# A change to a kernel

A Trainium2 kernel in raw Bass. Each change is traced through the code before it is run; then its result is given, and at the end why.

## The inputs

From the reference program:

~~~python
kernel_name = 'mk_decoder_preln_d4_seqx_r8_a0a6e4'
~~~

The reference program's inputs, by name, type and shape:

~~~text
x: float32 [16, 128, 128]
ctx_1024: float32 [16, 128, 128]
fside_SxS2_0: float32 [128, 128]
L0_attn_W_attn: float32 [128, 384]
L0_attn_W_proj: float32 [128, 128]
L0_xattn_ifgate_w: float32 [16, 384]
L0_xattn_ifgate_b: float32 [16]
L0_xattn_outnorm_w: float32 [128]
L0_ffn_w_gate: float32 [128, 8]
L0_ffn_w_noise: float32 [128, 8]
L0_ffn_Wd: float32 [8, 128, 64]
L0_ffn_bd: float32 [8, 64]
L0_ffn_Wu: float32 [8, 64, 128]
L0_ffn_bu: float32 [8, 128]
L1_attn_rotation_params: float32 [16, 8]
L1_attn_entangle_params: float32 [16, 8]
L1_xattn_ln_g: float32 [128]
L1_xattn_ln_b: float32 [128]
L1_xattn_cln_g: float32 [128]
L1_xattn_cln_b: float32 [128]
L1_xattn_Wq: float32 [128, 1024]
L1_xattn_Wkv: float32 [128, 128]
L1_xattn_Wo: float32 [1024, 128]
L1_xattn_Wff1: float32 [128, 1024]
L1_xattn_Wff2: float32 [512, 128]
L1_ffn_W1: float32 [512, 128]
L1_ffn_b1: float32 [512]
L1_ffn_W2: float32 [128, 512]
L1_ffn_b2: float32 [128]
L1_ffn_scale: float32 []
L2_attn_W_in: float32 [128, 512]
L2_attn_conv_w: float32 [256, 1, 4]
L2_attn_conv_b: float32 [256]
L2_attn_W_x: float32 [256, 96]
L2_attn_W_dt: float32 [64, 256]
L2_attn_b_dt: float32 [256]
L2_attn_A_log: float32 [256, 16]
L2_attn_D_param: float32 [256]
L2_attn_W_out: float32 [256, 128]
L2_xattn_W_q: float32 [128, 1024]
L2_xattn_W_k: float32 [128, 1024]
L2_xattn_W_v: float32 [128, 1024]
L2_xattn_W_out: float32 [1024, 128]
L2_xattn_b_out: float32 [128]
L2_ffn_w_gate: float32 [352, 128]
L2_ffn_w_up: float32 [352, 128]
L2_ffn_w_down: float32 [128, 352]
L3_attn_Wq: float32 [128, 512]
L3_attn_bq: float32 [512]
L3_attn_Wk: float32 [128, 512]
L3_attn_bk: float32 [512]
L3_attn_Wv: float32 [128, 512]
L3_attn_bv: float32 [512]
L3_attn_Wo: float32 [512, 128]
L3_attn_bo: float32 [128]
L3_attn_alpha: float32 [8, 64]
L3_attn_aug_param: float32 [1, 8, 64]
L3_attn_ln_scale: float32 [128]
L3_attn_ln_bias: float32 [128]
L3_xattn_w: float32 [1, 1, 128]
L3_xattn_u: float32 [1, 1, 128]
L3_ffn_gate_w: float32 [14, 128]
L3_ffn_w1: float32 [14, 128, 256]
L3_ffn_b1: float32 [14, 256]
L3_ffn_w2: float32 [14, 256, 128]
L3_ffn_b2: float32 [14, 128]
~~~

## The kernel

This version passes the check below. Parts that the changes do not touch are left out, as marked.

~~~python
from contextlib import ExitStack
import numpy as np
import concourse.bass as bass
from concourse import mybir
from concourse.alu_op_type import AluOpType as ALU
F32 = mybir.dt.float32
BF16 = mybir.dt.bfloat16
U32 = mybir.dt.uint32
I32 = mybir.dt.int32
ACT = mybir.ActivationFunctionType
AX = mybir.AxisListType
P = 128
NB = 16
D = 128
QUAD = 4
NQ = NB // QUAD
TOK = NB * P
QT = QUAD * P
FP4 = 16
# ... lines 20 to 53 left out
def after(eng, sem, value):
    if whole(value) and value <= 0:
        return
    eng.wait_ge(sem, value)
# ... lines 58 to 70 left out
        self.nc, self.G, self.tag, self.stack, self.sems = nc, G, tag, ExitStack(), []
# ... lines 72 to 77 left out
    def sb(self, name, shape, dt=F32):
        return self.stack.enter_context(self.nc.sbuf_tensor(f"{self.tag}_{name}", shape, dt))
# ... lines 80 to 105 left out
def row_stats(nc, s, src, eps, twice=False):
# ... lines 107 to 118 left out
        link = Link(dve, own, (HALF + 6) * half)
# ... lines 120 to 142 left out
        link = Link(pool, own_pool, 5 * half)
# ... lines 144 to 150 left out
def variances(nc, dve, own, done, G, bs, eps, twice, link=None):
    st, both, apart, spread = (G.st[:, bs], *(G.spread[:, n, bs] for n in range(3)))
    link = link or Link(dve, own)
# ... lines 154 to 168 left out
    link = Link(pool, own)
# ... lines 170 to 178 left out
    def __init__(self, nc, G, s, first=NB - QUAD, twice=False, eps=1e-5):
        self.nc, self.G, self.first, self.twice, self.eps = nc, G, first, twice, eps
        self.seen, self.own, self.own_pool = s.sem("ahead_seen"), s.sem("ahead_own"), s.sem("ahead_own_pool")
        self.ready, self.scaled = s.sem("ahead_ready"), s.sem("ahead_scaled")
        self.applied = 0
        G.begun = self
# ... lines 185 to 208 left out
        self.nc, self.G, self.first, self.applied, self.twice, self.eps = nc, G, begun.first, begun.applied, begun.twice, begun.eps
        self.own, self.own_pool, self.ready, self.scaled = (s.sem(n) for n in ("rest_own", "rest_own_pool", "rest_ready", "rest_scaled"))
# ... lines 211 to 232 left out
    def __init__(self, nc, G, s, weights, banks, gT=None, bT=None):
        self.nc, self.G, self.weights, self.banks, self.gT, self.bT = nc, G, weights, banks, gT, bT
        self.spent, G.spent = G.spent, []
        for handle in G.cleared:
            nc.release_semaphore(handle)
        G.cleared = []
        begun, G.begun = G.begun, None
# ... lines 240 to 246 left out
        nc, G = self.nc, self.G
# ... lines 248 to 254 left out
        nc, G = self.nc, self.G
# ... lines 256 to 263 left out
def layernorm(nc, G, tag, weights, src=None, outT=None, eps=1e-5, gT=None, bT=None, also=None, also_act=None,
              also_pool=None, also_pe=None, fetch=None, more=(), twice=False):
# ... lines 266 to 268 left out
        src, begun, G.begun = (lambda b: G.x[:, b, :]), G.begun, None
    first, G.started = not G.started, True
    spent, G.spent = G.spent, []
    for handle in G.cleared:
        nc.release_semaphore(handle)
    G.cleared = []
# ... lines 275 to 358 left out
def wide_attention(nc, G, cfg, gT=None, bT=None):
    U, DV, HALF = 2, 64, 4
# ... lines 361 to 365 left out
    with Scope(nc, G, cfg.tag) as s:
        S_BANKS, T_BANKS, O_BANK, RING = ((0, 1), (2, 3), 4, (5, 6, 7)) if own else ((0, 1, 2, 3), (4,), 5, (6, 7))
        lead = Lead(nc, G, s, cfg.tag, (2, 3, O_BANK, O_BANK), gT, bT)
        q_sb = s.sb("q", [P, 2, 8, P])
# ... lines 370 to 399 left out
        for D in range(STEPS + 3):
# ... lines 401 to 423 left out
            def project(name, b):
                bank = ring(name, b)
                wait_taken(pe, place[name, b] - len(RING))
                if name[0] == "q":
                    lead.wait(pe, b)
                if name == "kv":
                    nc.tensor.matmul(bank[:, 0:P], cfg.w["k"], cfg.kvT[:, b, :], start=True, stop=True)
                    mm = nc.tensor.matmul(bank[:, P:P + DV], cfg.kvT[:, b, :], cfg.w["v"], start=True, stop=True)
                elif name[0] == "v":
                    c0 = 512 * int(name[1])
                    mm = nc.tensor.matmul(bank, cfg.kvT[:, b, :], cfg.w["v"][:, c0:c0 + 512], start=True, stop=True)
                else:
                    tokens = G.xnT if name[0] == "q" else cfg.kvT
                    c0 = 4 * int(name[1])
                    for c in range(4):
                        mm = nc.tensor.matmul(bank[:, c * P:(c + 1) * P], cfg.w[name[0]][:, (c0 + c) * P:(c0 + c + 1) * P],
                                              tokens[:, b, :], start=True, stop=True)
                mm.then_inc(p_made, 1)
# ... lines 442 to 488 left out
                nc.tensor.matmul(S_of(0, 1)[:, 0:P], G.c["ones_row"], cfg.b_out, start=True, stop=True).then_inc(b_made, 1)
# ... lines 490 to 672 left out
def narrow_attention(nc, G, tag, w=None, q_scale=None):
    H, DH, U, VP = 16, 8, 2, 32
# ... lines 675 to 682 left out
        q_sb = s.sb("q", [P, 2, P])
# ... lines 684 to 701 left out
        O_BANK, X_BANK = 6, 7
# ... lines 703 to 712 left out
            def project(b):
                after(pe, p_taken, b)
                after(pe, added, b - 4)
                tokens = G.xnT[:, b, :]
                nc.tensor.matmul(G.ps[:, X_BANK, Q], w["wq"], tokens, start=True, stop=True)
                nc.tensor.matmul(G.ps[:, X_BANK, K], w["wk"], tokens, start=True, stop=True)
                nc.tensor.matmul(G.ps[:, X_BANK, V], tokens, w["wv"], start=True, stop=True).then_inc(p_made, 1)
# ... lines 720 to 763 left out
                        mm = nc.tensor.matmul(G.ps[:, X_BANK, E], oT[:, b % 2, i, :], w["wo"][:, i * P:(i + 1) * P],
                                              start=i == 0, stop=i == 3, skip_group_check=True)
# ... lines 766 to 928 left out
        self.nc, self.G, self.w = nc, G, G.w["l3_rwkv"]
# ... lines 930 to 944 left out
        nc, G = self.nc, self.G
# ... lines 946 to 951 left out
        quad = slice(t // 4 * QUAD, (t // 4 + 1) * QUAD)
# ... lines 953 to 961 left out
        link = Link(pool, self.zeroed)
# ... lines 963 to 968 left out
        nc, G = self.nc, self.G
# ... lines 970 to 999 left out
    def scan(self, dve, q, n, half):
        data, step = ((self.ekv, 1), (self.ek, 1), (self.ekv, -1), (self.ek, -1))[n]
        flat = lambda a: a.rearrange("p b t -> p (b t)")
        dve.wait_ge(self.ekv_set, q + 1)
        mine = slice(2 * half, 2 * half + 2)
        tiles = slice(q * QUAD + 2 * half, q * QUAD + 2 * half + 2)
        self.nc.vector.tensor_tensor_scan(flat(self.scans[n][:, mine, :])[:, ::step], flat(self.keep[:])[:, ::step],
                                          flat(data[:, tiles, :])[:, ::step], 0.0, ALU.mult, ALU.add).then_inc(self.scanned, 1)
# ... lines 1008 to 1013 left out
        quad = slice(q * QUAD, (q + 1) * QUAD)
# ... lines 1015 to 1017 left out
        quad = slice(q * QUAD, (q + 1) * QUAD)
# ... lines 1019 to 1038 left out
    CH = 4
    LAST = NQ - 1
    OUT = 4, 5
    with Scope(nc, G, "swiglu") as s:
        gate = s.sb("gate", [P, 2, QT])
        hidden = s.sb("hidden", [P, 2, CH, QT])
        made, gated, multiplied, out_made, added = (s.sem(n) for n in ("made", "gated", "multiplied", "out_made", "added"))
# ... lines 1046 to 1117 left out
    CH = ROWS = 4
# ... lines 1119 to 1127 left out
        placed, biased, prepared, near_set, even_set, rows_made, rows_set, h_made, gelued, z_made, z_set, out_made, added = (
            s.sem(n) for n in ("placed", "biased", "prepared", "near_set", "even_set", "rows_made", "rows_set", "h_made", "gelued",
                               "z_made", "z_set", "out_made", "added"))
# ... lines 1131 to 1239 left out
                nc.vector.tensor_scalar(even[:], even_ps, w["scale"], None, ALU.mult).then_inc(even_set, 1)
# ... lines 1241 to 1248 left out
                nc.vector.tensor_scalar(z[:], z_ps, w["scale"], None, ALU.mult).then_inc(z_set, 1)
# ... lines 1250 to 1312 left out
def top_two(nc, dve, own, G, logits, top8, work, gates, n, nb=NB, link=None):
    link = link or Link(dve, own)
# ... lines 1315 to 1334 left out
def l0_moe(nc, G):
    w = G.w["l0_moe"]
    E, CH = 8, 4
    layernorm(nc, G, "l0_moe", "l0_moe")
    with Scope(nc, G, "l0_moe") as s:
# ... lines 1340 to 1348 left out
        gated = s.sb("gated", [P, 2, CH, QT])
# ... lines 1350 to 1354 left out
        C_BANK = (1, 2, 3, 1)
# ... lines 1356 to 1463 left out
def l0_mlstm(nc, G):
    w = G.w["l0_mlstm"]
    H, DH, CAP, EPS = 8, 16, 15.0, 5e-5
# ... lines 1467 to 1470 left out
    with Scope(nc, G, "l0_mlstm") as s:
# ... lines 1472 to 1492 left out
        hid, square = s.sb("hid", [P, 4, 2, H, DH]), s.sb("square", [P, 2, H, DH])
# ... lines 1494 to 1527 left out
        E_BANK, S_BANK, O_BANK, R_BANK, G_BANK = (0, 1), (2, 3, 4, 5), 6, 7, (6, 7)
        block = s.block()
        @block.tensor
        def _(pe):
# ... lines 1532 to 1569 left out
            def exponents(b):
# ... lines 1571 to 1575 left out
                for part in range(2):
# ... lines 1577 to 1579 left out
                    heads = G.rows3_bf[:, j * H + 4 * part:j * H + 4 * part + 4]
# ... lines 1581 to 1616 left out
        def _(act):
            for n, gate in enumerate((gate_f, gate_i)):
                act.wait_ge(gates_made, n + 1)
                nc.scalar.activation(gate[:], G.ps[:, G_BANK[1 - n], 0:P], ACT.Tanh, bias=bias15[:, 1 - n:2 - n],
                                     scale=1.0 / CAP).then_inc(gates_set, 1)
# ... lines 1622 to 1768 left out
def l2_mamba(nc, G):
# ... lines 1770 to 1774 left out
    LAST = NQ * NS - 1
# ... lines 1776 to 1780 left out
    with Scope(nc, G, "l2_mamba") as s:
# ... lines 1782 to 1812 left out
        B_BANK, C_BANK, DA_BANK, SUM_BANK, X_BANK = 0, 1, (2, 3), (4, 5), (6, 7)
# ... lines 1814 to 1820 left out
        def _(pe):
# ... lines 1822 to 1844 left out
            def x_step(q):
# ... lines 1846 to 1849 left out
            def take_high(q, n):
                pe.wait_ge(high_set, 2 * q + n + 1)
                nc.tensor.matmul(G.ps[0:3 * M, BC_BANK, :], minus[:, n, :], high[:, n, :], start=False, stop=n == 1,
                                 skip_group_check=True).then_inc(high_taken, 1)
# ... lines 1854 to 1959 left out
        def _(act):
# ... lines 1961 to 1991 left out
            def decay(t, half):
# ... lines 1993 to 1995 left out
                nc.scalar.activation(bank4(DA_BANK[half])[:, :, 1:], th[:, q % 2, half, :, 1:], ACT.Exp,
                                     scale=a_scale[:, half, n:n + 1], bias=a_bias[:, half, n:n + 1]).then_inc((dA0_set, dA1_set)[half], 1)
# ... lines 1998 to 2050 left out
        def _(dve):
# ... lines 2052 to 2080 left out
            def scan(t, half):
                if half == 0:
                    dve.wait_ge(dBx0_set, t + 1)
                elif both_on_dve(t):
                    dve.wait_ge(dBx1_dve, dve_fed(t + 1))
                else:
                    dve.wait_ge(dBx1_pool, pool_fed(t + 1))
                dve.wait_ge((dA0_set, dA1_set)[half], t + 1)
                after(dve, (hc0_set, hc1_set)[half], t - 1)
                nc.vector.tensor_tensor_scan(flat(h[:, t % 2, half, :, :]), G.ps[:, DA_BANK[half], :],
                                             flat(dBx[:, t % 2, half, :, :]), 0.0, ALU.mult, ALU.add)\
                  .then_inc((h0_set, h1_set)[half], 1)
            def gated(q):
# ... lines 2094 to 2193 left out
def fp4(nc, link, src, out, work, small, done):
    n = src.shape[1]
    v = nc.vector
    scaled, step = (w[:, 0:n * FP4] for w in work)
    scale, inverse = (m[:, 0:n] for m in small)
    blocks = lambda a: a.rearrange("p (n k) -> p n k", k=FP4)
    link(v.tensor_reduce(scale, src, AX.X, ALU.max, apply_absolute_value=True))
# ... lines 2201 to 2207 left out
    v.tensor_tensor(out, blocks(scaled), along(scale, [P, n, FP4]), ALU.mult).then_inc(done, 1)
def l2_ffn_and_l3(nc, G):
    wf, w, we = G.w["l2_ffn"], G.w["l3_attn"], G.w["l3_moe"]
    I, IC = 352, [(0, 128), (128, 128), (256, 96)]
    H, DH, CH = 8, 64, 4
    E, EC = 14, 2
    LAST = NQ - 1
    with Scope(nc, G, "l23") as s:
        lead = Lead(nc, G, s, "l2_ffn", ())
        old = G.pack["l2_xattn"]
        hid = old[:, 0:QUAD * I].rearrange("p (b i) -> p b i", b=QUAD)
        h_scaled, h_step = old[:, QUAD * I:2 * QUAD * I], old[:, 2 * QUAD * I:3 * QUAD * I]
        gate = G.ctx1_flat[:, 0:2 * I].rearrange("p (n i) -> p n i", n=2)
        hidT = G.ctx1_flat[:, 2 * I:2 * I + 6 * P].rearrange("p (n c t) -> p n c t", n=2, c=3)
        xq = G.ctx1_flat[:, 2 * I + 6 * P:2 * I + 6 * P + QT]
# ... lines 2223 to 2229 stand in the diff
        fresh_bv = s.sb("fresh_bv", [P, CH])
        keep = s.sb("keep", [P, CH, QUAD, P])
        q_sb = s.sb("q", [P, CH, QT])
        qk = s.sb("qk", [P, CH, QT])
        s_row = s.sb("s_row", [H, QT])
        top = s.sb("top", [P, QUAD])
        probs = s.sb("probs", [P, QUAD, H])
        probsT = s.sb("probsT", [P, QT])
        sel_e = full(G, "const", "sel_e")
# ... lines 2239 to 2245 stand in the diff
        small = s.sb("small", [P, 6, QUAD])
        both, apart, spread, mean, ve, rs = (small[:, n, :] for n in range(6))
# ... lines 2248 to 2256 left out
        (x_evened, x_rounded, x_turned, x_copied, gu_made, gated, h_made, h_evened, h_rounded, h_turned, h_copied, f_made,
         f_added, rows_turned, w_turned, w_copied) = (s.sem(n) for n in (
# ... lines 2259 to 2263 left out
        (own, blank, dec_set, q_made, q_set, qk_set, s_made, s_copied, s_turned, shifted, exped, p_set, p_turned, p_copied,
         v_made, p_made, v_set, fed_set, aug_set, prod_set, o_set, out_made, out_copied, keep_set, var_ready, rstd, applied, added) = (s.sem(n) for n in (
             "own", "blank", "dec_set", "q_made", "q_set", "qk_set", "s_made", "s_copied", "s_turned", "shifted", "exped", "p_set",
             "p_turned", "p_copied", "v_made", "p_made", "v_set", "fed_set", "aug_set", "prod_set", "o_set", "out_made",
             "out_copied", "keep_set", "var_ready", "rstd", "applied", "added"))
# ... lines 2269 to 2271 left out
        (m_turned, m_copied, rated, less_max, e_exped, gates_set, gates_turned, gates_copied, h1_made, gelued, y_made, summed,
         bias_made, biased, clipped, finished, stored) = (s.sem(n) for n in (
             "m_turned", "m_copied", "rated", "less_max", "e_exped", "gates_set", "gates_turned", "gates_copied", "h1_made",
# ... lines 2275 to 2281 stand in the diff
        blocks = lambda a: a.rearrange("p (n k) -> p n k", k=FP4)
        wgT, wuT = (G.pack["l2_mamba"][:, n * I:(n + 1) * I] for n in range(2))
        wdT = G.pack["l2_mamba"][:, 2 * I:2 * I + 3 * D].rearrange("p (c d) -> p c d", c=3)
# ... lines 2285 to 2292 left out
        def _(pe):
# ... lines 2294 to 2301 left out
            def turn_wkv():
                for q in range(NQ):
                    for j in range(QUAD):
                        mm = nc.tensor.transpose(G.ps[:, q, j * P:(j + 1) * P], G.wkv[:, q * QUAD + j, :], G.c["ident"])
# ... lines 2306 to 2321 stand in the diff
                for c, (lo, rows) in enumerate(IC):
                    mm = nc.tensor.transpose(G.ps[0:rows, HT_BANK[j % 2], c * P:(c + 1) * P], hid[:, j, lo:lo + rows], G.c["ident"])
                mm.then_inc(h_turned, 1)
            def down(f):
                turn_hidden(f, 0)
                for j in range(QUAD):
                    if j + 1 < QUAD:
                        turn_hidden(f, j + 1)
                    pe.wait_ge(h_copied, QUAD * f + j + 1)
                    for c, (lo, rows) in enumerate(IC):
                        mm = nc.tensor.matmul(G.ps[:, F_BANK, j * P:(j + 1) * P], hidT[0:rows, j % 2, c, :], wdT[0:rows, c, :], start=c == 0,
                                              stop=c == 2)
# ... lines 2334 to 2344 stand in the diff
                pe.wait_ge(t_normed0, 2 * (q + 1))
                pe.wait_ge(t_normed1, 2 * (q + 1))
                after(pe, v_set, CH * q)
                for j in range(QUAD):
                    mm = nc.tensor.transpose(G.ps[:, N_BANK, j * P:(j + 1) * P], G.xn[:, q * QUAD + j, :], G.c["ident"])
                mm.then_inc(t_turned, 1)
            def queries_keys(q):
# ... lines 2352 to 2380 stand in the diff
                mm.then_inc(p_turned, 1)
                pe.wait_ge(p_copied, q + 1)
# ... lines 2383 to 2392 stand in the diff
                for j in range(QUAD):
                    mm = nc.tensor.transpose(G.ps[:, M_BANK, j * P:(j + 1) * P], G.xn[:, q * QUAD + j, :], G.c["ident"])
# ... lines 2395 to 2399 left out
                    mm = nc.tensor.matmul(G.ps[:, B_BANK, j * E:(j + 1) * E], G.xnT[:, q * QUAD + j, :], we["gate"], start=True, stop=True)
# ... lines 2401 to 2423 left out
            def second(q, e):
                pe.wait_ge(gelued, E * q + e + 1)
                after(pe, summed, QUAD * (E * q + e - 1))
                if (q, e) == (0, 1):
                    pe.wait_ge(out_copied, NQ)
# ... lines 2429 to 2437 left out
            pe.wait_ge(G.loaded["l3_attn"], 16)
            turn_x(0)
# ... lines 2440 to 2453 stand in the diff
            turn_tokens(0)
            pe.wait_ge(G.loaded["l3_moe"], 16)
            rate(0)
            first(0, 0)
            for j in range(QUAD):
                project(LAST, j)
# ... lines 2460 to 2477 left out
        def _(act):
            def take_x(f):
                act.wait_ge(x_turned, f + 1)
                after(act, gu_made, QUAD * f)
                nc.scalar.copy(xqT[:], G.ps[:, X_BANK, :]).then_inc(x_copied, 1)
# ... lines 2483 to 2489 stand in the diff
                    act.wait_ge(h_turned, QUAD * f + j + 1)
                    after(act, f_made, QUAD * f + j - 1)
                    nc.scalar.copy(hidT[:, j % 2, 0:2, :].rearrange("p c t -> p (c t)"), G.ps[:, bank, 0:2 * P])
                    nc.scalar.copy(hidT[0:96, j % 2, 2, :], G.ps[0:96, bank, 2 * P:3 * P]).then_inc(h_copied, 1)
            def take_attended(q):
                act.wait_ge(t_turned, q + 1)
                nc.scalar.copy(G.xnT[:, quad(q), :], heads4(G.ps[:, N_BANK, :])).then_inc(t_copied, 1)
            def take_q(q):
                for c in range(CH):
                    act.wait_ge(q_made, CH * q + c + 1)
                    after(act, o_set, CH * q)
                    nc.scalar.activation(q_sb[:, c, :], G.ps[:, Q_BANK[c % 2], :], ACT.Identity, bias=w["bq"][:, c:c + 1])\
                      .then_inc(q_set, 1)
            def take_out(q):
                act.wait_ge(out_made, q + 1)
                after(act, added, q - 1)
                nc.scalar.copy(out[:, q % 2, :, :], heads4(G.ps[:, O_BANK, :])).then_inc(out_copied, 1)
            def receptance(q):
                act.wait_ge(shift_set, q + 1)
                after(act, r_added, q)
                for j in range(QUAD):
                    b = q * QUAD + j
# ... lines 2512 to 2519 stand in the diff
                nc.scalar.copy(probsT[0:H, :], G.ps[0:H, T_BANK, :]).then_inc(p_copied, 1)
# ... lines 2521 to 2535 stand in the diff
            def exponentials(q):
# ... lines 2537 to 2550 left out
            nc.scalar.activation(decay[:], w["alpha"], ACT.Sigmoid).then_inc(dec_set, 1)
            act.wait_ge(w_turned, 1)
            nc.scalar.copy(wgT, G.ps[:, 4, 0:I])
            nc.scalar.copy(wuT, G.ps[:, 5, 0:I])
# ... lines 2555 to 2559 left out
            take_x(0)
# ... lines 2561 to 2576 stand in the diff
            for q in range(NQ):
                for e in range(E):
# ... lines 2579 to 2581 left out
                        exponentials(0)
# ... lines 2583 to 2588 stand in the diff
                    if e == E - 1 and q < LAST:
                        exponentials(q + 1)
        @block.vector
        def _(dve):
            link = Link(dve, own)
            def constants():
# ... lines 2595 to 2599 left out
                link.catch()
# ... lines 2601 to 2617 stand in the diff
                nc.vector.tensor_tensor(out_, blocks(scaled), along(scale, [P, scale.shape[1], FP4]), ALU.mult).then_inc(done, 1)
# ... lines 2619 to 2634 stand in the diff
                nc.vector.tensor_tensor(G.x[:, quad(f), :], G.x[:, quad(f), :], heads4(G.ps[:, F_BANK, :]), ALU.add).then_inc(f_added, 1)
                dve.wait_ge(f_added, f + 1)
                spreads(f, t_ready)
# ... lines 2638 to 2641 left out
            def stats(q):
                dve.wait_ge(out_copied, q + 1)
# ... lines 2644 to 2665 left out
                spreads(q, r_ready)
# ... lines 2667 to 2677 stand in the diff
                link(nc.vector.tensor_reduce(top[:], by_head, AX.X, ALU.max))
                nc.vector.tensor_tensor(probs[:], by_head, along(top[:], [P, QUAD, H]), ALU.subtract).then_inc(shifted, 1)
            def shares(q):
                dve.wait_ge(exped, q + 1)
                link(nc.vector.tensor_reduce(top[:], probs[:], AX.X, ALU.add))
                link(nc.vector.reciprocal(top[:], top[:]))
                nc.vector.tensor_tensor(probs[:], probs[:], along(top[:], [P, QUAD, H]), ALU.mult).then_inc(p_set, 1)
            def scan(q, c):
                slot, n = c % 2, CH * q + c + 1
                dve.wait_ge(v_set, n)
                dve.wait_ge(p_made, n)
                nc.vector.tensor_tensor(fed[:, slot, :], v_sb[:, slot, :], G.ps[:, P_BANK[slot], :], ALU.mult).then_inc(fed_set, 1)
                dve.wait_ge(fed_set, n)
                after(dve, o_set, n - 2)
                link(nc.vector.tensor_tensor_scan(state[:, slot, :], keep[:, c, :, :].rearrange("p b t -> p (b t)"),
                                                  fed[:, slot, :], 0.0, ALU.mult, ALU.add))
                nc.vector.tensor_tensor(state[:, slot, :], state[:, slot, :], q_sb[:, c, :], ALU.mult).then_inc(prod_set, 1)
# ... lines 2695 to 2712 left out
            def gather(q, e):
                dve.wait_ge(y_made, E * q + e + 1)
                after(dve, summed, QUAD * (E * q + e))
                for j in range(QUAD):
                    b = q * QUAD + j
                    nc.vector.scalar_tensor_tensor(G.xn[:, b, :], G.ps[:, Y_BANK[e % 2], j * P:(j + 1) * P], gates[:, j, e:e + 1],
                                                   G.xn[:, b, :], ALU.mult, ALU.add).then_inc(summed, 1)
            def take_biases(q, e):
                dve.wait_ge(summed, QUAD * (E * q + e + 1))
                dve.wait_ge(bias_made, q + 1)
                nc.vector.tensor_tensor(G.xn[:, quad(q), :], G.xn[:, quad(q), :], heads4(G.ps[:, B_BANK, :]), ALU.add).then_inc(biased, 1)
                dve.wait_ge(biased, q + 1)
            def close(q):
                dve.wait_ge(summed, QUAD * E * (q + 1))
                nc.vector.tensor_scalar(G.xn[:, quad(q), :], G.xn[:, quad(q), :], 100.0, -100.0, ALU.min, ALU.max).then_inc(clipped, 1)
                dve.wait_ge(clipped, q + 1)
                nc.vector.tensor_tensor(G.x[:, quad(q), :], G.x[:, quad(q), :], G.xn[:, quad(q), :], ALU.add).then_inc(finished, 1)
            lead.rest.early(dve, nc.vector, 0)
            round_x(0)
            scale_up(blocks(xq), x_scaled[:], x_scale[:], x_evened, 0, x_rounded)
# ... lines 2733 to 2735 left out
            round_x(1)
# ... lines 2737 to 2779 stand in the diff
                for e in range(E):
# ... lines 2781 to 2799 left out
        def _(pool):
            link = Link(pool, pool_own)
            def scale_x_up(f):
                pool.wait_ge(x_evened, f + 1)
                after(pool, x_turned, f)
                nc.gpsimd.tensor_tensor(blocks(xq), blocks(x_scaled[:]), along(x_scale[:], [P, QT // FP4, FP4]), ALU.mult)\
                  .then_inc(x_rounded, 1)
            def scale_hidden_up(f):
                pool.wait_ge(h_evened, f + 1)
                nc.gpsimd.tensor_tensor(blocks(old[:, 0:QUAD * I]), blocks(h_scaled), along(h_scale[:], [P, QUAD * I // FP4, FP4]), ALU.mult)\
                  .then_inc(h_rounded, 1)
            def attended_normals(q):
                pool.wait_ge(t_ready, q + 1)
                scales(nc, pool, None, t_scaled, G, quad(q), 1e-5, False)
                pool.wait_ge(t_scaled, q + 1)
                for b in range(NB)[quad(q)][2:4]:
                    normal(nc.gpsimd, G, b).then_inc(t_normed1, 1)
            def add_aug(q, c):
# ... lines 2818 to 2824 stand in the diff
            def add_out(q):
                mine, row = out[:, q % 2, :, :], lambda a: a.unsqueeze(1).broadcast_to([P, QUAD, D])
# ... lines 2827 to 2830 left out
            def shifts(q):
                mine = shift[:, quad(q)]
                pool.wait_ge(r_ready, q + 1)
                scales(nc, pool, None, r_scaled, G, quad(q), 1e-5, False)
                pool.wait_ge(r_scaled, q + 1)
                link(nc.gpsimd.tensor_tensor(mine, G.mean[:, quad(q)], G.rs[:, quad(q)], ALU.mult))
                nc.gpsimd.tensor_scalar(mine, mine, -1.0, None, ALU.mult).then_inc(shift_set, 1)
            def receive(q):
                pool.wait_ge(r_set, q + 1)
                link(nc.gpsimd.tensor_tensor(r[:], r[:], G.wkv_rows[:, quad(q), :], ALU.mult))
                nc.gpsimd.tensor_tensor(G.x[:, quad(q), :], G.x[:, quad(q), :], r[:], ALU.add).then_inc(r_added, 1)
# ... lines 2842 to 2852 left out
            scale_x_up(1)
# ... lines 2854 to 2878 stand in the diff
            received_normals(LAST - 1)
            receive(LAST)
            received_normals(LAST)
def load(nc, G, aps):
    @G.first.sync
    def _(sp):
# ... lines 2885 to 2918 left out
        G = State()
        def sb(name, shape, dt=F32):
            return stack.enter_context(nc.sbuf_tensor(name, shape, dt))
        G.x = sb("x", [P, NB, D])
        G.xn = sb("xn", [P, NB, D])
        G.xnT = sb("xnT", [P, NB, P])
        G.ctxT = sb("ctxT", [P, NB, P])
        G.ctx1_flat = sb("ctx1", [P, NB * 8 * 17 + 16])
        G.ctx1 = G.ctx1_flat[:, 0:NB * 8 * 17].rearrange("p (b k) -> p b k", b=NB)
        G.odd_at = G.ctx1_flat[:, 0:TOK]
        G.wkv = sb("wkv", [P, NB, P])
        G.wkv_rows = G.ctxT
        G.aps, G.out = aps, out
        G.st = sb("st", [P, NB, 2, 3])
        G.spread = sb("spread", [P, 3, NB])
        G.mean, G.rs, G.rs2, G.var, G.neg_half = (sb(name, [P, NB]) for name in ("mean", "rs", "rs2", "var", "neg_half"))
        G.ones = sb("ones", [P, 512])
        G.ident_bf = sb("ident_bf", [P, P], BF16)
        G.rows3_bf = sb("rows3_bf", [P, 32], BF16)
        G.mask_qk_bf = sb("mask_qk_bf", [P, P], BF16)
        G.mask_kq_bf = sb("mask_kq_bf", [P, P], BF16)
# ... lines 2940 to 2953 left out
        G.c = G.w["const"]
        G.c["ones_row"] = G.ones[0:1, 0:P]
        G.ps = stack.enter_context(nc.psum_tensor("ps", [P, 8, 512], F32))
# ... lines 2957 to 2963 left out
def constants():
# ... lines 2965 to 2971 left out
    heads = np.repeat(np.eye(16), 8, axis=0)
# ... lines 2973 to 2996 left out
def laid_out(a):
# ... lines 2998 to 3007 left out
    L["l1_xattn"] = dict(ln_g=by_feature(a["L1_xattn_ln_g"]), ln_b=by_feature(a["L1_xattn_ln_b"]),
                         cln_g=by_feature(a["L1_xattn_cln_g"]), cln_b=by_feature(a["L1_xattn_cln_b"]),
                         wq=heads_of_64(a["L1_xattn_Wq"]), wkk=np.tile(wkv[:, :64], (1, 2)), wv=wkv[:, 64:],
                         wo=rows_of_64(a["L1_xattn_Wo"]), wff1=a["L1_xattn_Wff1"], wff2=by_rows(a["L1_xattn_Wff2"]))
# ... lines 3012 to 3019 left out
    L["l2_xattn"] = dict(wq=heads_of_64(a["L2_xattn_W_q"]), wk=heads_of_64(a["L2_xattn_W_k"]), wv=a["L2_xattn_W_v"],
                         wo=rows_of_64(a["L2_xattn_W_out"]), b_out=a["L2_xattn_b_out"][None, :], bias=a["fside_SxS2_0"])
    rows352 = lambda m: by_rows(np.concatenate([m, np.zeros((384 - 352, D), m.dtype)]))
    L["l2_ffn"] = dict(wg=rows352(a["L2_ffn_w_gate"]), wu=rows352(a["L2_ffn_w_up"]), wd=a["L2_ffn_w_down"])
    heads = np.zeros((P, 4, 8))
# ... lines 3025 to 3027 left out
    L["l3_attn"] = dict(wq=a["L3_attn_Wq"], wk=a["L3_attn_Wk"], wv=a["L3_attn_Wv"], bq=b("bq"), bk=b("bk"), bv=b("bv"),
                        wo=by_rows(a["L3_attn_Wo"]), bo=a["L3_attn_bo"][None, :], alpha=b("alpha"), aug=b("aug_param"),
# ... lines 3030 to 3061 left out
~~~

## The check

Each version is built for the chip and then run in the instruction-level simulator with its race detector on. The run must end, and the outputs must be finite and agree with the reference within bounds. A version can fail by a data race, a semaphore race, a deadlock, NaN or inf, wrong values, a read of memory that it has not written, or a refusal by the build. The simulator fills memory that was never written with NaN and refuses most reads of bytes that still belong to an earlier tile.

## Change 1, to the kernel above

~~~diff
--- before.py
+++ after.py
@@ -2223,7 +2223,8 @@
         hidden = G.wkv[:].rearrange("p b t -> p (b t)").rearrange("p (n c t) -> p n c t", n=2, c=EC)
         h_scale, h_inverse = (s.sb(n, [P, QUAD * I // FP4]) for n in ("h_scale", "h_inverse"))
         x_scale, x_inverse = (s.sb(n, [P, QT // FP4]) for n in ("x_scale", "x_inverse"))
-        x_scaled, x_step = (s.sb(n, [P, QT]) for n in ("x_scaled", "x_step"))
+        x_scaled = s.sb("x_scaled", [P, QT])
+        x_step = h_step[:, 0:QT]
         xqT = s.sb("xqT", [P, QT])
         decay = s.sb("decay", [P, CH])
         fresh = s.sb("fresh", [P, CH])
@@ -2239,7 +2240,7 @@
         v_sb = s.sb("v", [P, 2, QT])
         fed = s.sb("fed", [P, 2, QT])
         state = s.sb("state", [P, 2, QT])
-        aug = s.sb("aug", [P, 2, QT])
+        aug = s.sb("aug", [P, CH, QT])
         o = s.sb("o", [P, CH, QT])
         out = s.sb("out", [P, 2, QUAD, D])
         st = s.sb("st", [P, QUAD, 2, 3])
@@ -2275,7 +2276,7 @@
              "gelued", "y_made", "summed", "bias_made", "biased", "clipped", "finished", "stored"))
         G.stored = True
         Q_BANK, K_BANK, S_BANK, T_BANK, V_BANK, P_BANK, O_BANK = (0, 1), (2, 3), 4, 4, (0, 1), (2, 3), 4
-        G_BANK, U_BANK, X_BANK, F_BANK, HT_BANK, N_BANK = 5, 6, 7, 7, (5, 6), 0
+        G_BANK, U_BANK, X_BANK, F_BANK, HT_BANK, N_BANK = (5, 4), (6, 7), 4, 7, (5, 6), 0
         Y_BANK, M_BANK, B_BANK = (5, 4), 6, 7
         block = s.block()
         quad = lambda q: slice(q * QUAD, (q + 1) * QUAD)
@@ -2306,16 +2307,21 @@
                     mm.then_inc(rows_turned, 1)
             def turn_x(f):
                 pe.wait_ge(x_rounded, f + 1)
-                after(pe, f_added, f)
+                after(pe, p_copied, f - 1)
+                after(pe, h_made, QUAD * f)
                 for j in range(QUAD):
                     mm = nc.tensor.transpose(G.ps[:, X_BANK, j * P:(j + 1) * P], xq[:, j * P:(j + 1) * P], G.c["ident"])
                 mm.then_inc(x_turned, 1)
             def gate_up(f, j):
                 pe.wait_ge(x_copied, f + 1)
-                after(pe, h_made, QUAD * f + j)
-                after(pe, h_copied, QUAD * f)
-                nc.tensor.matmul(G.ps[:, G_BANK, 0:I], xqT[:, j * P:(j + 1) * P], wgT, start=True, stop=True)
-                nc.tensor.matmul(G.ps[:, U_BANK, 0:I], xqT[:, j * P:(j + 1) * P], wuT, start=True, stop=True).then_inc(gu_made, 1)
+                if j == 0:
+                    after(pe, h_copied, QUAD * f)
+                if j == 1:
+                    after(pe, f_added, f)
+                if j > 1:
+                    pe.wait_ge(h_made, QUAD * f + j - 1)
+                nc.tensor.matmul(G.ps[:, G_BANK[j % 2], 0:I], xqT[:, j * P:(j + 1) * P], wgT, start=True, stop=True)
+                nc.tensor.matmul(G.ps[:, U_BANK[j % 2], 0:I], xqT[:, j * P:(j + 1) * P], wuT, start=True, stop=True).then_inc(gu_made, 1)
             def turn_hidden(f, j):
                 pe.wait_ge(h_rounded, f + 1)
                 after(pe, h_copied, QUAD * f + j - 1)
@@ -2334,11 +2340,14 @@
                     mm.then_inc(f_made, 1)
             def project(q, j):
                 pe.wait_ge(o_set, CH * (q + 1))
-                pe.wait_ge(p_copied, q + 1)
+                if j == 0:
+                    pe.wait_ge(p_copied, q + 1)
+                    pe.wait_ge(h_made, QUAD * min(q + 3, NQ))
+                    nc.tensor.matmul(G.ps[:, O_BANK, :], G.c["ones_row"], w["bo"].unsqueeze(1).broadcast_to([1, QUAD, D]), start=True,
+                                     stop=False, skip_group_check=True)
                 for c in range(CH):
-                    nc.tensor.matmul(G.ps[:, O_BANK, j * P:(j + 1) * P], o[:, c, j * P:(j + 1) * P],
-                                     w["wo"][:, c * D:(c + 1) * D], start=c == 0, stop=False)
-                mm = nc.tensor.matmul(G.ps[:, O_BANK, j * P:(j + 1) * P], G.c["ones_row"], w["bo"], start=False, stop=True)
+                    mm = nc.tensor.matmul(G.ps[:, O_BANK, j * P:(j + 1) * P], o[:, c, j * P:(j + 1) * P],
+                                          w["wo"][:, c * D:(c + 1) * D], start=False, stop=c == CH - 1, skip_group_check=True)
                 if j == QUAD - 1:
                     mm.then_inc(out_made, 1)
             def turn_attended(q):
@@ -2352,29 +2361,34 @@
                 pe.wait_ge(t_copied, q + 1)
                 after(pe, fed_set, CH * q)
                 for c in range(CH):
+                    if c > 0 and q > 0:
+                        project(q - 1, c - 1)
                     after(pe, qk_set, CH * q + max(c - 1, 0))
                     nc.tensor.matmul(G.ps[:, Q_BANK[c % 2], :], w["wq"][:, c * P:(c + 1) * P], G.xnT[:, quad(q), :], start=True, stop=True)
                     nc.tensor.matmul(G.ps[:, K_BANK[c % 2], :], w["wk"][:, c * P:(c + 1) * P], G.xnT[:, quad(q), :], start=True, stop=True)\
                       .then_inc(q_made, 1)
+                if q > 0:
+                    project(q - 1, QUAD - 1)
             def attend(q):
-                after(pe, out_copied, q)
-                for c in range(CH):
-                    pe.wait_ge(qk_set, CH * q + c + 1)
-                    mm = nc.tensor.matmul(G.ps[0:H, S_BANK, :], w["heads"][:, c * H:(c + 1) * H], qk[:, c, :], start=c == 0,
-                                          stop=c == CH - 1)
-                mm.then_inc(s_made, 1)
                 def v(c):
                     after(pe, fed_set, CH * q + max(c - 1, 0))
                     pe.wait_ge(q_set, CH * (q + 1))
                     nc.tensor.matmul(G.ps[:, V_BANK[c % 2], :], w["wv"][:, c * P:(c + 1) * P], G.xnT[:, quad(q), :], start=True, stop=True)\
                       .then_inc(v_made, 1)
                 v(0)
+                after(pe, out_copied, q)
+                pe.wait_ge(h_made, QUAD * min(q + 2, NQ))
+                for c in range(CH):
+                    pe.wait_ge(qk_set, CH * q + c + 1)
+                    mm = nc.tensor.matmul(G.ps[0:H, S_BANK, :], w["heads"][:, c * H:(c + 1) * H], qk[:, c, :], start=c == 0,
+                                          stop=c == CH - 1)
+                mm.then_inc(s_made, 1)
+                v(1)
                 pe.wait_ge(s_copied, q + 1)
                 for j in range(QUAD):
                     mm = nc.tensor.matmul(G.ps[:, T_BANK, j * H:(j + 1) * H], s_row[:, j * P:(j + 1) * P],
                                           G.c["ident"][0:H, 0:H], start=True, stop=True)
                 mm.then_inc(s_turned, 1)
-                v(1)
                 pe.wait_ge(p_set, q + 1)
                 for j in range(QUAD):
                     mm = nc.tensor.transpose(G.ps[0:H, T_BANK, j * P:(j + 1) * P], probs[:, j, :], G.c["ident"])
@@ -2383,10 +2397,17 @@
                 for c in range(CH):
                     if c == 2 and q < LAST:
                         down(q + 1)
+                    if c == 2 and q + 2 < NQ:
+                        turn_x(q + 2)
                     if c >= 2:
                         v(c)
                     nc.tensor.matmul(G.ps[:, P_BANK[c % 2], :], sel_e[:, c * P:(c + 1) * P], probsT[:],
                                      start=True, stop=True).then_inc(p_made, 1)
+                    if c >= 2 and q + 2 < NQ:
+                        gate_up(q + 2, c - 2)
+                if q + 2 < NQ:
+                    gate_up(q + 2, 2)
+                    gate_up(q + 2, 3)
             def turn_tokens(q):
                 pe.wait_ge(m_normed, QUAD * (q + 1))
                 after(pe, gates_copied, q)
@@ -2440,14 +2461,10 @@
             for j in range(QUAD):
                 gate_up(0, j)
             down(0)
+            turn_x(1)
+            for j in range(QUAD):
+                gate_up(1, j)
             for q in range(NQ):
-                if q < LAST:
-                    turn_x(q + 1)
-                for j in range(QUAD):
-                    if q < LAST:
-                        gate_up(q + 1, j)
-                    if q > 0:
-                        project(q - 1, j)
                 turn_attended(q)
                 queries_keys(q)
                 attend(q)
@@ -2483,7 +2500,7 @@
             def silu(f, j):
                 act.wait_ge(gu_made, QUAD * f + j + 1)
                 after(act, h_made, QUAD * f + j - 1)
-                nc.scalar.activation(gate[:, j % 2, :], G.ps[:, G_BANK, 0:I], ACT.Silu).then_inc(gated, 1)
+                nc.scalar.activation(gate[:, j % 2, :], G.ps[:, G_BANK[j % 2], 0:I], ACT.Silu).then_inc(gated, 1)
             def take_hidden(f):
                 for j in range(QUAD):
                     bank = HT_BANK[j % 2]
@@ -2512,8 +2529,13 @@
                     ins = nc.scalar.activation(r[:, j, :], G.x[:, b, :], ACT.Sigmoid, bias=shift[:, b:b + 1], scale=G.rs[:, b:b + 1])
                 ins.then_inc(r_set, 1)
             def attend(q):
+                for c in range(CH):
+                    after(act, o_set, CH * q)
+                    nc.scalar.activation(aug[:, c, :], q_sb[:, c, :], ACT.Sigmoid, scale=w["aug"][:, c:c + 1]).then_inc(aug_set, 1)
                 act.wait_ge(s_made, q + 1)
                 nc.scalar.copy(s_row[:], G.ps[0:H, S_BANK, :]).then_inc(s_copied, 1)
+                if q > 1:
+                    receptance(q - 2)
                 act.wait_ge(shifted, q + 1)
                 nc.scalar.activation(probs[:], probs[:], ACT.Exp, scale=DH ** -0.5).then_inc(exped, 1)
                 act.wait_ge(p_turned, q + 1)
@@ -2521,15 +2543,17 @@
                 for c in range(CH):
                     if c == 2 and q < LAST:
                         take_hidden(q + 1)
+                    if c == 2 and q + 2 < NQ:
+                        take_x(q + 2)
                     act.wait_ge(v_made, CH * q + c + 1)
                     after(act, fed_set, CH * q + max(c - 1, 0))
                     nc.scalar.activation(v_sb[:, c % 2, :], G.ps[:, V_BANK[c % 2], :], ACT.Identity,
                                          bias=fresh_bv[:, c:c + 1], scale=fresh[:, c:c + 1]).then_inc(v_set, 1)
-                    after(act, o_set, CH * q + max(c - 1, 0))
-                    nc.scalar.activation(aug[:, c % 2, :], q_sb[:, c, :], ACT.Sigmoid, scale=w["aug"][:, c:c + 1])\
-                      .then_inc(aug_set, 1)
-                if q > 0:
-                    receptance(q - 1)
+                    if c >= 2 and q + 2 < NQ:
+                        silu(q + 2, c - 2)
+                if q + 2 < NQ:
+                    silu(q + 2, 2)
+                    silu(q + 2, 3)
             def take_tokens(q):
                 act.wait_ge(m_turned, q + 1)
                 nc.scalar.copy(G.xnT[:, quad(q), :], heads4(G.ps[:, M_BANK, :])).then_inc(m_copied, 1)
@@ -2561,16 +2585,15 @@
             for j in range(QUAD):
                 silu(0, j)
             take_hidden(0)
+            take_x(1)
+            for j in range(QUAD):
+                silu(1, j)
             act.wait_ge(keep_set, 1)
             for q in range(NQ):
-                if q < LAST:
-                    take_x(q + 1)
-                    for j in range(QUAD):
-                        silu(q + 1, j)
+                take_attended(q)
+                take_q(q)
                 if q > 0:
                     take_out(q - 1)
-                take_attended(q)
-                take_q(q)
                 attend(q)
             take_tokens(0)
             act.wait_ge(G.loaded["l3_moe"], 16)
@@ -2583,6 +2606,7 @@
                     if e == 5:
                         take_gates(q)
                     if (q, e) == (0, 5):
+                        receptance(LAST - 1)
                         receptance(LAST)
                     if e == 10 and q < LAST:
                         take_tokens(q + 1)
@@ -2601,17 +2625,19 @@
                 link.note(nc.vector.memset(keep[:, :, :, 0:1], 0.0))
                 nc.vector.tensor_tensor(fresh_bv[:], fresh[:], w["bv"], ALU.mult).then_inc(keep_set, 1)
                 link.catch()
+            def find_scales(src, scale):
+                link(nc.vector.tensor_reduce(scale, src, AX.X, ALU.max, apply_absolute_value=True))
+                link(nc.vector.tensor_scalar(scale, scale, 1.0 / 6.0, 1e-12, ALU.mult, ALU.max))
             def scale_down(src, scale, inverse, scaled):
                 n = src.shape[1]
-                link(nc.vector.tensor_reduce(scale, src, AX.X, ALU.max, apply_absolute_value=True))
-                link(nc.vector.tensor_scalar(scale, scale, 1.0 / 6.0, 1e-12, ALU.mult, ALU.max))
                 link(nc.vector.reciprocal(inverse, scale))
                 link(nc.vector.scalar_tensor_tensor(blocks(scaled), src, 1.0 - 2.0 ** -24, along(inverse, [P, n, FP4]), ALU.mult, ALU.mult))
             def find_steps(scaled, step):
                 link(nc.vector.tensor_scalar(step.bitcast(U32), scaled.bitcast(U32), 0x7F800000, None, ALU.bitwise_and))
                 link(nc.vector.tensor_scalar(step, step, 1.0, 1.5 * 2.0 ** 22, ALU.max, ALU.mult))
-            def round_off(scaled, step, evened):
+            def add_steps(scaled, step):
                 link(nc.vector.tensor_tensor(scaled, scaled, step, ALU.add))
+            def take_steps_off(scaled, step, evened):
                 nc.vector.tensor_tensor(scaled, scaled, step, ALU.subtract).then_inc(evened, 1)
             def scale_up(out_, scaled, scale, evened, f, done):
                 dve.wait_ge(evened, f + 1)
@@ -2619,16 +2645,21 @@
             def round_x(f):
                 lead.rest.wait_normed(dve, f)
                 after(dve, x_rounded, f)
-                scale_down(G.xn[:, quad(f), :].rearrange("p b (n k) -> p (b n) k", k=FP4), x_scale[:], x_inverse[:], x_scaled[:])
-                find_steps(x_scaled[:], x_step[:])
-                round_off(x_scaled[:], x_step[:], x_evened)
+                src = G.xn[:, quad(f), :].rearrange("p b (n k) -> p (b n) k", k=FP4)
+                find_scales(src, x_scale[:])
+                scale_down(src, x_scale[:], x_inverse[:], x_scaled[:])
+                find_steps(x_scaled[:], x_step)
+                add_steps(x_scaled[:], x_step)
+                take_steps_off(x_scaled[:], x_step, x_evened)
             def times_gate(f, j):
                 dve.wait_ge(gated, QUAD * f + j + 1)
                 after(dve, h_turned, QUAD * f)
-                nc.vector.tensor_tensor(hid[:, j, :], gate[:, j % 2, :], G.ps[:, U_BANK, 0:I], ALU.mult).then_inc(h_made, 1)
+                nc.vector.tensor_tensor(hid[:, j, :], gate[:, j % 2, :], G.ps[:, U_BANK[j % 2], 0:I], ALU.mult).then_inc(h_made, 1)
             def hidden_scales(f):
                 dve.wait_ge(h_made, QUAD * (f + 1))
                 after(dve, h_rounded, f)
+                find_scales(blocks(old[:, 0:QUAD * I]), h_scale[:])
+            def hidden_down():
                 scale_down(blocks(old[:, 0:QUAD * I]), h_scale[:], h_inverse[:], h_scaled)
             def add_down(f):
                 dve.wait_ge(f_made, QUAD * (f + 1))
@@ -2667,11 +2698,10 @@
             def received_spreads(q):
                 dve.wait_ge(r_added, q + 1)
                 spreads(q, m_ready)
-            def multiply(q):
-                for c in range(CH):
-                    dve.wait_ge(q_set, CH * q + c + 1)
-                    nc.vector.scalar_tensor_tensor(qk[:, c, :], G.ps[:, K_BANK[c % 2], :], w["bk"][:, c:c + 1], q_sb[:, c, :],
-                                                   ALU.add, ALU.mult).then_inc(qk_set, 1)
+            def multiply(q, c):
+                dve.wait_ge(q_set, CH * q + c + 1)
+                nc.vector.scalar_tensor_tensor(qk[:, c, :], G.ps[:, K_BANK[c % 2], :], w["bk"][:, c:c + 1], q_sb[:, c, :],
+                                               ALU.add, ALU.mult).then_inc(qk_set, 1)
             def subtract_top(q):
                 dve.wait_ge(s_turned, q + 1)
                 by_head = G.ps[:, T_BANK, 0:QUAD * H].rearrange("p (b h) -> p b h", b=QUAD)
@@ -2737,43 +2767,57 @@
             for j in range(QUAD):
                 times_gate(0, j)
             hidden_scales(0)
+            hidden_down()
             find_steps(h_scaled, h_step)
-            round_off(h_scaled, h_step, h_evened)
+            add_steps(h_scaled, h_step)
+            take_steps_off(h_scaled, h_step, h_evened)
             scale_up(blocks(old[:, 0:QUAD * I]), h_scaled, h_scale[:], h_evened, 0, h_rounded)
             add_down(0)
+            times_gate(1, 0)
             normals(0)
+            for j in range(1, QUAD):
+                times_gate(1, j)
             for q in range(NQ):
                 f = q + 1
                 if f < NQ:
-                    for j in range(QUAD):
-                        times_gate(f, j)
+                    hidden_scales(f)
+                multiply(q, 0)
+                if f < NQ:
+                    hidden_down()
+                multiply(q, 1)
+                if f < NQ:
+                    find_steps(h_scaled, h_step)
+                multiply(q, 2)
+                if f < NQ:
+                    add_steps(h_scaled, h_step)
+                multiply(q, 3)
+                if f < NQ:
+                    take_steps_off(h_scaled, h_step, h_evened)
                 if q > 0:
                     stats(q - 1)
-                multiply(q)
+                subtract_top(q)
                 if q > 0:
                     apply(q - 1)
-                if f < NQ:
-                    hidden_scales(f)
-                subtract_top(q)
-                if f < NQ:
-                    find_steps(h_scaled, h_step)
                 shares(q)
-                if f < NQ:
-                    round_off(h_scaled, h_step, h_evened)
+                if f + 1 < NQ:
+                    round_x(f + 1)
+                scan(q, 0)
+                scan(q, 1)
                 if q > 1:
                     received_spreads(q - 2)
-                scan(q, 0)
-                scan(q, 1)
-                if f + 1 < NQ:
-                    round_x(f + 1)
+                if f < NQ:
+                    add_down(f)
+                scan(q, 2)
                 if q > 0:
                     attended_spreads(q - 1)
-                scan(q, 2)
-                if f < NQ:
-                    add_down(f)
+                if f + 1 < NQ:
+                    times_gate(f + 1, 0)
                 scan(q, 3)
                 if f < NQ:
                     normals(f)
+                if f + 1 < NQ:
+                    for j in range(1, QUAD):
+                        times_gate(f + 1, j)
             below_max(0)
             for q in range(NQ):
                 best_two(q)
@@ -2818,7 +2862,7 @@
                 pool.wait_ge(prod_set, CH * q + c + 1)
                 pool.wait_ge(aug_set, CH * q + c + 1)
                 after(pool, out_made, q)
-                nc.gpsimd.tensor_tensor(o[:, c, :], state[:, c % 2, :], aug[:, c % 2, :], ALU.add).then_inc(o_set, 1)
+                nc.gpsimd.tensor_tensor(o[:, c, :], state[:, c % 2, :], aug[:, c, :], ALU.add).then_inc(o_set, 1)
             def out_scale(q):
                 pool.wait_ge(var_ready, q + 1)
                 nc.gpsimd.tensor_tensor(rs, ve, G.neg_half[:, 0:QUAD], ALU.pow).then_inc(rstd, 1)
@@ -2854,25 +2898,27 @@
             attended_normals(0)
             for q in range(NQ):
                 f = q + 1
+                if f < NQ:
+                    scale_hidden_up(f)
                 if q > 0:
                     out_scale(q - 1)
+                if q > 1:
+                    receive(q - 2)
+                if q > 0:
                     add_out(q - 1)
+                if f + 1 < NQ:
+                    scale_x_up(f + 1)
+                add_aug(q, 0)
+                add_aug(q, 1)
                 if f < NQ:
-                    scale_hidden_up(f)
+                    attended_normals(f)
+                add_aug(q, 2)
+                if q > 0:
+                    shifts(q - 1)
+                add_aug(q, 3)
                 if q > 1:
                     received_normals(q - 2)
-                add_aug(q, 0)
-                add_aug(q, 1)
-                if f + 1 < NQ:
-                    scale_x_up(f + 1)
-                if q > 0:
-                    shifts(q - 1)
-                add_aug(q, 2)
-                add_aug(q, 3)
-                if f < NQ:
-                    attended_normals(f)
-                if q > 0:
-                    receive(q - 1)
+            receive(LAST - 1)
             out_scale(LAST)
             add_out(LAST)
             shifts(LAST)
~~~

### Trace

Step 1. Hunks in diff order.
- `x_step` becomes `h_step[:, 0:QT]`; `aug` grows from 2 to `CH` slots.
- Banks: G (5,4), U (6,7), X 4, with S/T/O still 4, F 7, HT (5,6).
- PE `turn_x` and `gate_up` get new waits. `project` starts with a full-bank bias matmul, then accumulates with `start=False`.
- PE `queries_keys` holds `project(q-1, ·)`. `attend` reorders v(0), scores and v(1). `turn_x(q+2)` and `gate_up(q+2, ·)` move into its c loop and right behind it, and f=1 is primed before the loop.
- ACT: `silu` bank; four aug sigmoids ahead of the scores; `receptance(q-2)`; `take_x`/`silu(q+2)` inside; `take_out` after `take_q`; `receptance(LAST-1)` at (0,5).
- DVE: FP4 helpers split and interleaved with `multiply(q, c)`; `round_x(f+1)` before the scans.
- Pool: order changed; `receive(q-2)` in the loop, `receive(LAST-1)` after it.

Step 2. Does `x_step` overlap live `h_step` data? `h_step` is QUAD*I = 1408 wide and 512 of it is shared. Only DVE touches either. At q=0 the order is `find_steps(h_scaled, h_step)`, `add_steps`, `take_steps_off`, then `round_x(2)`. At the start `round_x(0)` and `round_x(1)` finish before the first hidden `find_steps`. Pool reads only `x_scaled` and `x_scale`, kept by `after(dve, x_rounded, f)`. The first write into `old` now comes earlier, in `round_x(0)`; how the previous scope releases that pack is in left-out lines.

Step 3. Space: minus 2048 B, plus 4096 B per partition, a growth of 2 KiB. The total cannot be formed. Slots of `aug`: ACT waits `after(act, o_set, CH * q)`, so all four slots of q-1 were consumed, and Pool waits `aug_set` CH*q+c+1.

Step 4. Startup banks. ACT copies `wgT` from bank 4, and `turn_x(0)` now writes bank 4. Its printed waits are `x_rounded` 1 and two empty ones. A `w_copied` semaphore exists, but its waits lie outside the printed lines, as does the PE code before `turn_x(0)`. No race can be asserted. Next, `gate_up(0,0)` writes 5 and 6, `gate_up(0,1)` writes 4 and 7 after `x_copied` 1, (0,2) waits `h_made` 1, (0,3) waits `h_made` 2. Each pair is freed by the product that read it.

Step 5. f=1 before the loop: `turn_x(1)` waits `x_rounded` 2 and `h_made` 4, so silu of (0,3) has left bank 4. `gate_up(1,0)` waits `h_copied` 4 for banks 5 and 6. `gate_up(1,1)` waits `f_added` 1 for bank 7. DVE runs `add_down(0)`, then `times_gate(1,0)`. The gate slots hold: silu(1,2) waits `h_made` 5. Pool's overwrite of `xq` waits `x_turned`.

Step 6. q=0 on PE. v(0) writes bank 0 after `q_set` 4. Scores write bank 4 after `h_made` 8, which covers G(1,3). v(1) writes bank 1, whose Q was read by `q_set` 4. The T writes follow `s_copied` 1; the second set follows `p_set` 1. At c=2 `down(1)` needs `h_rounded` 2, given by Pool's `scale_hidden_up(1)` after `h_evened` 2, which DVE issues before `subtract_top`. `turn_x(2)` needs `x_rounded` 3 from Pool's `scale_x_up(2)`, which follows `round_x(2)`, which DVE issues before scan(0,0), and `p_copied` 1 frees bank 4. v(2) needs `fed_set` 1.

Step 7. Is there a cycle in that tail? `gate_up(2,1)` waits `f_added` 2; DVE has `add_down(1)` after scan(0,1). `gate_up(2,2)` waits `h_made` 9; DVE does `times_gate(2,0)` after scan(0,2), which needs v_set 3 and p_made 3, both issued earlier. Pool's `attended_normals(1)` waits `t_ready` 2, given by `add_down(1)` before scan(0,2). scan(0,3) wants `o_set` 2, reached before that. ACT takes `take_hidden(1)`, `take_x(2)`, v2, silu(2,0), v3, silu(2,1), in PE's order. The wait graph is acyclic.

Step 8. q=1. `project(0,0)` waits `o_set` 4, `p_copied` 1 and `h_made` 12; DVE finished `times_gate(2,3)` before its q=1 pass. ACT's `take_out(0)` follows `take_q(1)`, and PE needs only `qk_set` 6 for its last Q, so `out_made` 1 arrives. Scores wait `out_copied` 1. `stats(0)` precedes `subtract_top(1)`, which is served after `out_copied`. At q=3 the `min` caps `h_made` at 16, the true total.

Step 9. Arithmetic of `project`. The bias matmul moves [1, QUAD, D] into 512 columns, one bank, with `start=True`; it clears and then sets every column's bit. The Trainium skill's PSUM page says a matmul without the first flag adds where the bit is set. Each 128-column slice therefore receives bias plus four products, the old sum in another order. K=1 with `ones_row` was used before, and a 3-D moving operand into a flat bank is used by Q and K. The step-0 source only repeats a read.

Step 10. Pool and receptance. q=2: ACT `receptance(0)` needs `shift_set` 1, given by `shifts(0)` in q=1. Pool `receive(0)` waits `r_set` 1, before `add_out(1)`. ACT reaches it after `s_made` 3, which needs `out_copied` 2; `take_out(1)` wants `out_made` 2 and only `added` 0. `received_spreads(0)` then has `r_added` 1. q=3 repeats with 1. The one `r` tile is guarded by `after(act, r_added, q)`.

Step 11. The tail. Pool now runs `receive(2)`, then `out_scale(3)`, `add_out(3)`, `shifts(3)`. `receive(2)` waits `r_set` 3 from `receptance(2)` at ACT's (0,5). DVE's `apply(3)`, and `received_spreads(2)`, thus depend on ACT reaching e=5, while ACT depends on PE, whose `second(0,e)` waits `summed` 4(e-1) from DVE. If DVE asks for `rstd` 4 or `r_added` 3 at a very early expert, this closes a cycle. The positions are in left-out lines. PE can run about two experts ahead of the gathers, which leaves slack. The printed lines show no cycle.

Step 12. Handover to the MoE banks: Y is (5,4), M 6, B 7. `down(3)` waited `h_copied` 16. `p_set` 4 comes from DVE after `add_down(3)`, so bank 7 is free. `second(0,1)` waits `out_copied` NQ for bank 4.

Step 13. Weighing. No certain fault appears. The two open points are the bank 4 write at startup and the DVE position against `receive(LAST-1)`; of these the second is the likelier trouble, as a deadlock. The riskiest printed access is gate and score traffic sharing bank 4, closed by `pe.wait_ge(h_made, QUAD * min(q + 2, NQ))` and `after(pe, p_copied, f - 1)`. The forecast is a pass.

Verdict before the run: it passes the check (chance of passing: 70 in 100).

### Result

The version failed with a data race.

~~~text
RaceCondition: Single-core race (core 0)
READ(l23_q) without proper synchronization with prior op WRITE(l23_q) which is Activation instruction #1767, but this READ is only synchronized with Activation instructions through #1766.
Prior Instruction I-18033 : ACT Activation wait:S[l23_q_made]>=3 out=[dt.float32@l23_q_set+1024:[[2048, 128], [1, 512]]] in=[dt.float32@ps_set:[[4096, 128], [1, 512]], dt.float32@w_l3_attn_set+1538:[[2484, 128], [1, 1]], 1, 0] func=ActivationFunctionType.Identity  update:S[l23_q_set]++1
Current Instruction I-18038 : ACT Activation out=[dt.float32@l23_aug_set+1024:[[2048, 128], [1, 512]]] in=[dt.float32@l23_q_set+1024:[[2048, 128], [1, 512]], 0, dt.float32@w_l3_attn_set+2194:[[2484, 128], [1, 1]], 0] func=ActivationFunctionType.Sigmoid  update:S[l23_aug_set]++1
~~~

## Trying a fix

The message names ACT's sigmoid into `aug` at element 1024, slot c=2, reading the `q_sb` slot that ACT's Identity in `take_q(0)` writes (`l23_q_made` >= 3). That write is Activation #1767; the read is covered only through #1766, c=1. The coverage came indirectly: ACT waits `q_made` 4, PE issues that pair after `qk_set` 2, and DVE's second product waited `q_set` 2. Nothing carries `q_set` 3 or 4 back to ACT. Queue order alone does not cover a read after a write. Formerly each sigmoid followed a `v_made` wait, behind PE's `pe.wait_ge(q_set, CH * (q + 1))`; change 1's hoisted loop of sigmoids lost that. The repair must wait for `q_set` at CH*q+c+1 before each read. Waiting inside the loop serves every slot and quad and keeps the hoist. The other moved ACT reads that are printed keep their waits.

~~~diff
--- before.py
+++ after.py
@@ -2532,4 +2532,5 @@
                 for c in range(CH):
                     after(act, o_set, CH * q)
+                    act.wait_ge(q_set, CH * q + c + 1)
                     nc.scalar.activation(aug[:, c, :], q_sb[:, c, :], ACT.Sigmoid, scale=w["aug"][:, c:c + 1]).then_inc(aug_set, 1)
                 act.wait_ge(s_made, q + 1)
~~~

Each sigmoid now starts after the completion of the write that fills its slot. `take_q(q)` has already issued all four increments of `q_set` before `attend(q)`, so the wait cannot deadlock, and no count or space changes. The first fault may hide a later one: the `receive(LAST - 1)` order against DVE's left-out expert positions, or a stale read in a left-out line. The printed bank and slot waits hold, so a pass is likely. Chance of passing: 84 in 100.

The patched version passed the check.

The pass confirms that the wait on `q_set` removes the reported race, and that no other fault stops this check; the patched version was not run on a chip. The patch cures the fault. Each slot waits for exactly its own write, so no order beyond that is added, and the four sigmoids stay ahead of the scores. The try's "must wait for `q_set` at CH*q+c+1 before each read" is too strict: slots 0 and 1 were already ordered, and one wait for `q_set` at CH*(q+1) ahead of the loop would also cover every slot.

## Why change 1 failed

The rule comes from the message: even between two instructions of ACT with no drain between them, when one reads what the other wrote, the checker demands that waits order them, either directly or by way of another engine. The tries recount rightly how slots 0 and 1 were ordered in a roundabout way and slots 2 and 3 were not.

Harm on a chip is unclear. The Trainium skill's VectorE page says same-engine order does not make such a read safe, also for a ScalarE accumulator output used as `scale`, but that one intervening DVE op removed it. Here three activations stand between write and read at q=0, and that measurement was not of this ScalarE case.

The trace in hindsight. What step 3 says holds, but it left a gap. It checked the output side of the moved sigmoid, the `aug` slots, and Pool's wait on `aug_set`, but never asked who had written the input `q_sb[:, c, :]` and what wait covered it. Step 1 listed "four aug sigmoids ahead of the scores" without listing the `v_made` wait they left behind. Carrying ACT's waits in `take_q` back to `q_set`, slot by slot, would have shown the gap.

Step 13's "No certain fault appears" is therefore false, and the forecast of a pass with it.

Step 11's worry about `receive(LAST - 1)` did not come true: the patched version keeps that placement and ran to the end, so the left-out DVE positions close no cycle there. Step 13 ranked that deadlock as the likelier trouble. The startup write to bank 4, its other open point, brought no failure either.

To carry over. When an instruction moves ahead of a wait on its own engine, trace what that wait ordered for each of its inputs, including a producer on the same engine whose completion came back through another engine.
